# Retention chunk loop: order of score, transpose and copy work on TensorE, ScalarE and VectorE, and a regrouped cross-chunk state product

A Trainium2 kernel in raw Bass, reviewed for correctness before it was run.

## The reference

~~~python
import numpy as np
import jax
import jax.numpy as jnp
def _softmax(x, axis=-1):
    return jax.nn.softmax(x, axis=axis)
def _gelu(x):
    return jax.nn.gelu(x, approximate=True)
def _silu(x):
    return jax.nn.silu(x)
def _sigmoid(x):
    return jax.nn.sigmoid(x)
def _layernorm(x, axis=-1, eps=1e-05):
    m = jnp.mean(x, axis=axis, keepdims=True)
    v = jnp.var(x, axis=axis, keepdims=True)
    return (x - m) / jnp.sqrt(v + eps)
def _scatter_add(tgt, idx, src, axis=0):
    return tgt.at[idx].add(src)
def _segment_sum(src, seg, n):
    return jax.ops.segment_sum(src, seg, n)
kernel_name = 'mk_prb_d1_jaxref_r4_e9536c'
def setup_inputs(seed: int=0):
    np.random.seed(seed)
    _w = jnp.asarray
    def _L0_attn_setup():
        import jax, jax.numpy as jnp
        import numpy as np
        D_MODEL = 256
        N_HEADS = 16
        D_HEAD = D_MODEL // N_HEADS
        B, T = (2, 512)
        EPS = 1e-05
        key = jax.random.key(seed)
        ks = jax.random.split(key, 5)
        s = 1.0 / np.sqrt(D_MODEL)
        return {'x': jax.random.normal(ks[0], (B, T, D_MODEL), dtype=jnp.float32), 'W_q': jax.random.normal(ks[1], (D_MODEL, D_MODEL), dtype=jnp.float32) * s, 'W_k': jax.random.normal(ks[2], (D_MODEL, D_MODEL), dtype=jnp.float32) * s, 'W_v': jax.random.normal(ks[3], (D_MODEL, D_MODEL), dtype=jnp.float32) * s, 'W_o': jax.random.normal(ks[4], (D_MODEL, D_MODEL), dtype=jnp.float32) * s, 'gn_weight': jnp.ones((D_MODEL,), dtype=jnp.float32), 'gn_bias': jnp.zeros((D_MODEL,), dtype=jnp.float32)}
    _L0_attn_in = _L0_attn_setup()
    def _L0_ffn_setup():
        import jax, jax.numpy as jnp
        import numpy as np
        D, H, O, E, TOPK = (256, 1024, 256, 8, 2)
        B, L = (2, 512)
        ROUTE_SCALE = 1.0
        key = jax.random.key(seed)
        ks = jax.random.split(key, 7)
        gb = float(np.sqrt(6.0 / (E + D)))
        return {'x': jax.random.normal(ks[0], (B, L, D), dtype=jnp.float32), 'gate_w': jax.random.uniform(ks[1], (E, D), jnp.float32, -gb, gb), 'gate_b': jnp.zeros((E,), jnp.float32), 'w1': jax.random.normal(ks[2], (E, D, H), jnp.float32) * 0.02, 'b1': jnp.zeros((E, H), jnp.float32), 'w2': jax.random.normal(ks[3], (E, H, O), jnp.float32) * 0.02, 'b2': jnp.zeros((E, O), jnp.float32)}
    _L0_ffn_in = _L0_ffn_setup()
    _d = {'L0_attn_x': _L0_attn_in['x'], 'L0_attn_W_q': _L0_attn_in['W_q'], 'L0_attn_W_k': _L0_attn_in['W_k'], 'L0_attn_W_v': _L0_attn_in['W_v'], 'L0_attn_W_o': _L0_attn_in['W_o'], 'L0_attn_gn_weight': _L0_attn_in['gn_weight'], 'L0_attn_gn_bias': _L0_attn_in['gn_bias'], 'L0_ffn_gate_w': _L0_ffn_in['gate_w'], 'L0_ffn_gate_b': _L0_ffn_in['gate_b'], 'L0_ffn_w1': _L0_ffn_in['w1'], 'L0_ffn_b1': _L0_ffn_in['b1'], 'L0_ffn_w2': _L0_ffn_in['w2'], 'L0_ffn_b2': _L0_ffn_in['b2']}
    _x0 = _d['L0_attn_x']
    _d['L0_attn_x'] = jax.random.normal(jax.random.fold_in(jax.random.key(seed), 1), (4, 1024, 256), dtype=_x0.dtype)
    del _x0
    return _d
def reference(L0_attn_x, L0_attn_W_q, L0_attn_W_k, L0_attn_W_v, L0_attn_W_o, L0_attn_gn_weight, L0_attn_gn_bias, L0_ffn_gate_w, L0_ffn_gate_b, L0_ffn_w1, L0_ffn_b1, L0_ffn_w2, L0_ffn_b2):
    def _L0_attn_ref(x, W_q, W_k, W_v, W_o, gn_weight, gn_bias):
        import jax, jax.numpy as jnp
        import numpy as np
        D_MODEL = 256
        N_HEADS = 16
        D_HEAD = D_MODEL // N_HEADS
        B, T = (2, 512)
        EPS = 1e-05
        b, t, dm = x.shape
        h, dh = (N_HEADS, D_HEAD)
        gammas = 1.0 - 2.0 ** (-5.0 - jnp.arange(h, dtype=jnp.float32))
        q = (x @ W_q.T).reshape(b, t, h, dh)
        k = (x @ W_k.T).reshape(b, t, h, dh)
        v = (x @ W_v.T).reshape(b, t, h, dh)
        idx = jnp.arange(t)
        diff = idx[:, None] - idx[None, :]
        pow_ = jnp.maximum(diff, 0).astype(jnp.float32)
        decay = jnp.where(diff >= 0, gammas[:, None, None] ** pow_, 0.0)
        scale = jnp.sqrt(jnp.float32(dh))
        attn = jnp.einsum('bihd,bjhd->bhij', q, k) * decay[None] / scale
        y = jnp.einsum('bhij,bjhd->bihd', attn, v)
        mean = y.mean(axis=(1, 3), keepdims=True)
        var = y.var(axis=(1, 3), keepdims=True)
        yn = (y - mean) / jnp.sqrt(var + EPS)
        yn = yn.reshape(b, t, dm) * gn_weight + gn_bias
        return yn @ W_o.T
    def _L0_ffn_ref(x, gate_w, gate_b, w1, b1, w2, b2):
        import jax, jax.numpy as jnp
        import numpy as np
        D, H, O, E, TOPK = (256, 1024, 256, 8, 2)
        B, L = (2, 512)
        ROUTE_SCALE = 1.0
        Bb, Ll, Dd = x.shape
        N = Bb * Ll
        x_flat = x.reshape(N, Dd)
        logits = x_flat @ gate_w.T + gate_b
        probs = jax.nn.softmax(logits * ROUTE_SCALE, axis=-1)
        topk_vals, topk_idx = jax.lax.top_k(probs, TOPK)
        dense_gate = jnp.zeros((N, E), probs.dtype).at[jnp.arange(N)[:, None], topk_idx].set(topk_vals)
        h = jax.nn.relu(jnp.einsum('nd,edh->neh', x_flat, w1) + b1)
        y = jnp.einsum('neh,eho->neo', h, w2) + b2
        out_flat = jnp.einsum('ne,neo->no', dense_gate, y)
        return out_flat.reshape(Bb, Ll, O)
    x = L0_attn_x
    xn = _layernorm(x, axis=-1)
    x = x + _L0_attn_ref(xn, L0_attn_W_q, L0_attn_W_k, L0_attn_W_v, L0_attn_W_o, L0_attn_gn_weight, L0_attn_gn_bias) + _L0_ffn_ref(xn, L0_ffn_gate_w, L0_ffn_gate_b, L0_ffn_w1, L0_ffn_b1, L0_ffn_w2, L0_ffn_b2)
    return x
_drawn_inputs = setup_inputs
def setup_inputs(seed=0):
    import zlib
    import numpy as np
    out = dict(_drawn_inputs(seed))
    spreads = {'L0_attn_gn_weight': (1.0, 0.2),
     'L0_attn_gn_bias': (0.0, 0.1),
     'L0_ffn_gate_b': (0.0, 0.721),
     'L0_ffn_b1': (0.0, 0.474),
     'L0_ffn_b2': (0.0, 0.1)}
    factors = {}
    for name, (base, spread) in spreads.items():
        noise = np.random.default_rng([zlib.crc32(name.encode()), seed]).standard_normal(out[name].shape)
        drawn = base * np.exp(spread * noise) if base else spread * noise
        out[name] = jnp.asarray(drawn.astype(out[name].dtype))
    for name, factor in factors.items():
        out[name] = (out[name] * factor).astype(out[name].dtype)
    return out
~~~

## The kernel before

This version passed the check below.

Parts that the change does not touch are left out, as marked.

~~~python
from contextlib import ExitStack
import numpy as np
import concourse.bass as bass
from concourse import mybir
F32 = mybir.dt.float32
FR = mybir.dt.float32r
BF16 = mybir.dt.bfloat16
I32 = mybir.dt.int32
ALU = mybir.AluOpType
ACT = mybir.ActivationFunctionType
AX = mybir.AxisListType.X
P = 128
B, T, D = 4, 1024, 256
KC = D // P
NT = B * T // P
CB = T // P
H, DH = 16, 16
HP = P // DH
HB = 4
NB = H // HB
QH = 2
QR = QH * DH
E, F = 8, 1024
FC = F // P
SLOT = 256
SJ = SLOT // P
NS = (2 * NT * P - E) // SLOT + E
NK = NT * P // SLOT
EPS = 1e-5
GRP = 4
NG = NT // GRP
BIG = 1e30
W = D + 2
PASSES = ((0, 0), (0, 1), (1, 0))
def constants():
# ... lines 36 to 40 left out
    same = local[:, None] == local[None, :]
    decay = np.stack([same * (gam[c * HP + local] ** P)[:, None] for c in range(KC)], 1)
    keep = np.ones((P, NT + 1))
    keep[:, ::CB] = 0.0
    cols = {
# ... lines 46 to 52 left out
        "slot_rows": np.tile(np.arange(NK) * float(SLOT), (P, 1)),
        "slot_no": np.tile(np.arange(NS) * 1.0, (P, 1)),
        "pair_no": (np.arange(NT)[None, :, None] * P + i[:, None, None]).repeat(2, 2).reshape(P, -1) * 2.0
        + np.tile([0.0, 1.0], NT),
        "spare_no": 2.0 * NT * P + i[:, None] * SJ + np.arange(SJ)[None, :],
        "rank_low": np.tile(E - np.arange(E) * 1.0, (P, 1)),
# ... lines 59 to 73 left out
def within(n, count):
    return not isinstance(n, int) or 0 <= n < count
def wait(eng, sem, value):
    if isinstance(value, int) and value <= 0:
        return
    eng.wait_ge(sem, value)
def build(nc, where, x, wq_t, wkv_t, wo_t, gn, gate_t, gate_b, w1, w2, b1, b2, const, out):
    xs_rows = nc.dram_tensor("xs_rows", [NS * SLOT, W], F32).ap()
    pair_rows = nc.dram_tensor("pair_rows", [2 * NT * P + SLOT, D], F32).ap()
# ... lines 83 to 86 left out
    with ExitStack() as ctx:
        def sb(name, shape, dt=F32):
            return ctx.enter_context(nc.sbuf_tensor(name, shape, dt))
        def sem(name):
            return ctx.enter_context(nc.semaphore(name))
        class Arena:
            def __init__(self, name, words, dt):
                self.t, self.words, self.at = sb(name, [P, words], dt), words, 0
            def __call__(self, *dims):
                n = int(np.prod(dims))
                a = self.t[:, self.at:self.at + n]
                self.at += n
# ... lines 99 to 105 left out
        C = {k: cst[:, a:b] for k, (a, b) in where.items()}
# ... lines 107 to 155 left out
        fr.at = diag_at + 2 * KC * F
        kq_t = fr(2, 2, 2, KC * P)
        k_r = fr(2, 2, D)
        fr.at = diag_at + 4 * KC * F
        s_r = fr(2, 2, NB, HB * P)
        state_r = fr(2, KC * P)
        def v_part(par, part, g0=0, groups=NB):
            return bass.AP(v_wide.tensor, v_wide[:, par, g0, part * DH:part * DH + 1].offset,
# ... lines 164 to 199 left out
        ps = ctx.enter_context(nc.psum_tensor("ps", [P, 8, 512], F32))
        s = {}
        for name in (
# ... lines 203 to 206 left out
            "xc0 xc1 rc0 rc1 xt_psum xt_h xt_l kv_psum q_psum k_f k_h k_l v_f v_h v_l q_f kqt_psum kqt_h kqt_l q_diag0 q_diag1 "
            "s_psum s_f s_h s_l_pool s_l_dve y_psum across_done u_psum st_t st_f st_h st_l y_f yt_psum y_t y_stats "
            "fence scat0 scat1 r_zero "
            "gn_chain gn_avg_psum gn_var gn_std gn_ab yn_f yn_h yn_l o_psum x_res_in0 x_res_in1 x_res_in2 x_res_in3 "
# ... lines 211 to 217 left out
        def _(sp):
# ... lines 219 to 237 left out
            def queries_to_diagonal(n, par):
                wait(sp, s["s_psum"], NB * (n - 1))
                sp.wait_ge(s["kqt_h"], n + 1)
                sp.wait_ge(s["kqt_l"], n + 1)
                for h in range(HP):
                    r = slice(h * DH, (h + 1) * DH)
                    sp.dma_start(q_diag[r, par, :, :, h % QH * P:(h % QH + 1) * P].bitcast(F32).rearrange("p s c i -> p (s c) i"),
                                 kq_t[r, par, 1].bitcast(F32).rearrange("p s (c i) -> p (s c) i", c=KC)).then_inc(s[f"q_diag{par}"], 16)
            sp.wait_ge(s["ln_xn"], 1)
            tokens_stage(0, 0)
# ... lines 248 to 293 left out
            bias_load(0, 0)
            sp.wait_ge(s["s_l_pool"], NB // 2 * NT)
            sp.wait_ge(s["s_l_dve"], NB // 2 * NT)
            slot_load(1, 1)
            def slot_step(sl, par):
# ... lines 299 to 326 left out
        def _(pool):
            nc.gpsimd.memset(spare_rows[:], 0.0).then_inc(s["zeroed"], 1)
            nc.gpsimd.memset(state_r.bitcast(F32), 0.0).then_inc(s["r_zero"], 1)
            for par in range(2):
                nc.gpsimd.memset(q_diag[:, par].bitcast(F32), 0.0).then_inc(s["r_zero"], 1)
# ... lines 332 to 348 left out
            def step(i, par):
                if within(i, NT):
                    for g in (0, 2):
                        pool.wait_ge(s["s_h"], NB * i + g + 1)
                        wait(pool, s["y_psum"], i - 1)
                        nc.gpsimd.tensor_tensor(s_r[:, par, 1, g], s_f[:, g],
                                                s_r[:, par, 0, g].bitcast(F32), ALU.subtract).then_inc(s["s_l_pool"], 1)
                n, np_ = i + 1, 1 - par
                if within(n, NT):
                    pool.wait_ge(s["k_h"], n + 1)
                    nc.gpsimd.tensor_tensor(k_r[:, np_, 1], kq_f[:, np_, 0:D], k_r[:, np_, 0].bitcast(F32), ALU.subtract).then_inc(s["k_l"], 1)
                if within(i - 1, NT):
                    pool.wait_ge(s["st_h"], i)
                    nc.gpsimd.tensor_tensor(state_r[:, 1], state_f.rearrange("p c i -> p (c i)"),
                                            state_r[:, 0].bitcast(F32), ALU.subtract).then_inc(s["st_l"], 1)
                if within(i + 2, NT):
                    chunk_scatter(i + 2, par)
# ... lines 366 to 384 left out
            run_steps(pool, 0, NS + 1, 2, NS - 1, slot_step)
            for q in range(NT // 2):
                pool.wait_ge(s[f"pair_in{q % 4}"], q // 4 * 16 + 16)
                nc.gpsimd.tensor_tensor(y_pair[:, q % 4, :, 0], y_pair[:, q % 4, :, 0], y_pair[:, q % 4, :, 1], ALU.add).then_inc(s["y_sum"], 1)
        @block.scalar
        def _(act):
            def ln_std(g, par):
                act.wait_ge(s["ln_var"], g + 1)
                nc.scalar.activation(std[:, par], mean_var[:, par, :, 1], ACT.Sqrt, bias=eps_col[:, 0:1]).then_inc(s["ln_std"], 1)
            def ln_copies(g, par):
                wait(act, s["ln_logit_psum"], g - 1)
                for k in range(KC):
                    act.wait_ge(s["ln_t_psum"], KC * g + k + 1)
                    nc.scalar.activation(x_grp_t[:, par, k], ps[:, 2 * par + k, :], ACT.Copy).then_inc(s["ln_t_sb"], 1)
                act.wait_ge(s["ln_xg"], g + 1)
                nc.scalar.activation(xn[:, bass.ds(g * GRP, GRP), :], x_grp[:, par], ACT.Copy).then_inc(s["ln_xn"], 1)
            def ln_logit_copy(g, par):
                act.wait_ge(s["ln_logit_psum"], g + 1)
                wait(act, s["ln_back_psum"], g - 1)
                nc.scalar.activation(logit_t[:, par], ps[0:E, 4 + par, :], ACT.Copy).then_inc(s["ln_logit_t"], 1)
            def step(g, par):
                if within(g + 1, NG):
                    ln_std(g + 1, 1 - par)
                if within(g, NG):
                    ln_copies(g, par)
                if within(g - 1, NG):
                    ln_logit_copy(g - 1, 1 - par)
            def proj_weight_high(n):
                dst, name = ((wq, "wq_in"), (wkv, "wkv_in"), (wo, "wo_in"))[n]
                act.wait_ge(s[name], 16)
                nc.scalar.activation(dst[:].rearrange("p s k n -> p s (k n)")[:, 0], w_raw[n], ACT.Copy).then_inc(s["w_split_h"], 1)
            for g in range(-1, NG + 1):
                step(g, g % 2)
                if g >= NG - 3 and g < NG:
                    proj_weight_high(g - (NG - 3))
            def w_high(k, sl, par):
                raw, parts_ = ((w1_raw, w1_r), (w2_raw, w2_r))[k]
                act.wait_ge(s[f"w{k + 1}_in{par}"], (sl - par) * 8 + 16)
                wait(act, s["ys_psum"] if k else s["h_psum"], sl - 1 if k else FC // 2 * (sl - 1))
                nc.scalar.activation(parts_[par][:, 0], raw[par], ACT.Copy).then_inc(s[f"w{k + 1}_h"], 1)
            def score_high(i, par, g):
                act.wait_ge(s["s_f"], NB * i + g + 1)
                wait(act, s["y_psum"], i - 1)
                nc.scalar.activation(s_r[:, par, 0, g], s_f[:, g], ACT.Copy).then_inc(s["s_h"], 1)
            def chunk(i, par):
                n, np_ = i + 1, 1 - par
                if within(n, NT):
                    act.wait_ge(s["kqt_psum"], n + 1)
                    wait(act, s["across_done"], n - 1)
                    nc.scalar.activation(kq_t[:, np_, :, 0], ps[:, 5, :].rearrange("p (w n) -> p w n", w=2), ACT.Copy).then_inc(s["kqt_h"], 1)
                if within(i, NT):
                    score_high(i, par, 0)
                    score_high(i, par, 1)
                if within(i + 2, NT):
                    m = i + 2
                    act.wait_ge(s["xt_psum"], m + 1)
                    wait(act, s["q_psum"], m - 1)
                    nc.scalar.activation(xt[:, par, 0], ps[:, 4, 0:256], ACT.Copy).then_inc(s["xt_h"], 1)
                if within(i, NT):
                    score_high(i, par, 2)
                    score_high(i, par, 3)
                if isinstance(i, int) and i == -2:
                    act.wait_ge(s["r_zero"], 4)
                    act.wait_ge(s["route"], 1)
                    nc.scalar.activation(rt[2], rt[1], ACT.Exp).then_inc(s["route_exp"], 1)
                if isinstance(i, int) and i == NT - 1:
                    w_high(0, 0, 0)
                if within(n, NT):
                    act.wait_ge(s["k_f"], n + 1)
                    wait(act, s["u_psum"], n - 1)
                    nc.scalar.activation(k_r[:, np_, 0], kq_f[:, np_, 0:D], ACT.Copy).then_inc(s["k_h"], 1)
                if within(i - 1, NT):
                    act.wait_ge(s["st_f"], i + 1)
                    act.wait_ge(s["across_done"], i)
                    nc.scalar.activation(state_r[:, 0], state_f.rearrange("p c i -> p (c i)"), ACT.Copy).then_inc(s["st_h"], 1)
                if within(n, NT):
                    act.wait_ge(s["v_f"], n + 1)
                    wait(act, s["y_psum"], n - 1)
                    nc.scalar.activation(v_part(np_, 0), v_f[:, np_].rearrange("p (g h d) -> p g h d", g=NB, h=HB), ACT.Copy).then_inc(s["v_h"], 1)
                if within(i - 2, NT):
                    m = i - 2
                    act.wait_ge(s["yt_psum"], m + 1)
                    nc.scalar.activation(y_t[:, bass.ds(m, 1)].rearrange("p a c i -> p (a c i)"), ps[:, 6, 0:256], ACT.Copy).then_inc(s["y_t"], 1)
                if within(i + 2, NT):
                    m = i + 2
                    act.wait_ge(s["k_f"], m + 1)
                    wait(act, s["v_l"], m - 1)
                    nc.scalar.activation(v_f[:, par], ps[:, 4, D:2 * D], ACT.Copy).then_inc(s["v_f"], 1)
            run_steps(act, -2, NT, 4, 28, chunk)
            def xs_high(sl, par):
                act.wait_ge(s["xst_psum"], sl + 1)
                wait(act, s["h_psum"], FC // 2 * sl)
                nc.scalar.activation(xs_r[:, 0], ps[:, par, :], ACT.Copy).then_inc(s["xst_h"], 1)
            def hidden(sl, par, hp):
                m = sl * (FC // 2) + hp
                act.wait_ge(s["h_psum"], m + 1)
                wait(act, s["h_l"], m - 3)
                for o in range(2):
                    last = nc.scalar.activation(h_f[hp][:, o * SLOT:(o + 1) * SLOT], ps[:, 2 + hp, o * SLOT:(o + 1) * SLOT], ACT.Relu,
# ... lines 484 to 522 left out
                nc.scalar.activation(yn_r[:, par, 0].rearrange("p c (t i) -> p t c i", t=4), y_t[:, hb * 4:hb * 4 + 4],
                                     ACT.Copy).then_inc(s["yn_h"], 1)
            for hb in range(2 * B):
                norm_half(hb, hb % 2)
        @block.tensor
        def _(pe):
            pe.wait_ge(s["consts_in"], 16)
            pe.wait_ge(s["small_in"], 32)
            def parts(out_ap, lhs, rhs, start, stop, **kw):
                for n, (a, b) in enumerate(PASSES):
                    last = pe.matmul(out_ap, lhs(a), rhs(b), start=start and n == 0, stop=stop and n == 2, **kw)
                return last
            def ln_transposes(g, par):
                pe.wait_ge(s["ln_xg"], g + 1)
                wait(pe, s["ln_t_sb"], KC * (g - 1))
                for k in range(KC):
                    for t in range(GRP):
                        last = pe.transpose(ps[:, 2 * par + k, t * P:(t + 1) * P], x_grp[:, par, t, k * P:(k + 1) * P], ident)
                    last.then_inc(s["ln_t_psum"], 1)
            def ln_logits(g, par):
                pe.wait_ge(s["ln_t_sb"], KC * (g + 1))
                wait(pe, s["ln_logit_t"], g - 1)
                for k in range(KC):
                    last = pe.matmul(ps[0:E, 4 + par, :], gate_w[:, k, :], x_grp_t[:, par, k, :], start=(k == 0), stop=(k == KC - 1))
                last.then_inc(s["ln_logit_psum"], 1)
            def ln_back(g, par):
                pe.wait_ge(s["ln_logit_t"], g + 1)
                wait(pe, s["ln_logit"], g - 1)
                for t in range(GRP):
                    last = pe.transpose(ps[:, 6 + par, t * E:(t + 1) * E], logit_t[:, par, t * P:(t + 1) * P], ident[0:E, 0:E])
                last.then_inc(s["ln_back_psum"], 1)
            def ln_step(g, par):
                if within(g, NG):
                    ln_transposes(g, par)
                if within(g - 1, NG):
                    ln_logits(g - 1, 1 - par)
                if within(g - 2, NG):
                    ln_back(g - 2, par)
            for g in range(NG + 2):
                ln_step(g, g % 2)
            def x_transposes(n, par):
                pe.wait_ge(s[f"xc{par}"], (n - par) * 8 + 16)
                wait(pe, s["v_f"], n)
                for k in range(KC):
                    last = pe.transpose(ps[:, 4, k * P:(k + 1) * P], x_chunk[par][:, k * P:(k + 1) * P], ident)
                last.then_inc(s["xt_psum"], 1)
            def projections(n, par):
                pe.wait_ge(s["xt_h"], n + 1)
                pe.wait_ge(s["xt_l"], n + 1)
                for m, (a, b) in enumerate(PASSES):
                    for k in range(KC):
                        last = pe.matmul(ps[:, 4, :], xt[:, par, a, k * P:(k + 1) * P], wkv[:, b, k, :],
                                         start=(m == 0 and k == 0), stop=(m == 2 and k == KC - 1))
                last.then_inc(s["kv_psum"], 1)
                wait(pe, s["kqt_h"], n)
                wait(pe, s["kqt_l"], n)
                for m, (a, b) in enumerate(PASSES):
                    for k in range(KC):
                        last = pe.matmul(ps[:, 5, 0:D], xt[:, par, a, k * P:(k + 1) * P], wq[:, b, k, :],
                                         start=(m == 0 and k == 0), stop=(m == 2 and k == KC - 1))
                last.then_inc(s["q_psum"], 1)
            def kq_transposes(n, par):
                pe.wait_ge(s["k_f"], n + 1)
                pe.wait_ge(s["q_f"], n + 1)
                for c in range(2 * KC):
                    last = pe.transpose(ps[:, 5, c * P:(c + 1) * P], kq_f[:, par, c * P:(c + 1) * P], ident)
                last.then_inc(s["kqt_psum"], 1)
            def scores(n, par):
                pe.wait_ge(s["kqt_h"], n + 1)
                pe.wait_ge(s["kqt_l"], n + 1)
                pe.wait_ge(s[f"q_diag{par}"], (n - par) * 64 + 128)
                for c in range(KC):
                    for m, (a, b) in enumerate(PASSES):
                        for g in range(NB):
                            rows = slice(g * QR, (g + 1) * QR)
                            if c == 0 and m == 0:
                                wait(pe, s["s_f"], NB * (n - 1) + g + 1 if not isinstance(n, int) or n > 0 else 0)
                            last = pe.matmul(ps[:, g, c * QH * P:(c + 1) * QH * P], kq_t[rows, par, 0, a, c * P:(c + 1) * P],
                                             q_diag[rows, par, b, c], start=(m == 0), stop=(m == 2))
                            if c == KC - 1 and m == 2:
                                last.then_inc(s["s_psum"], 1)
            def across(n, par):
                wait(pe, s["st_h"], n)
                wait(pe, s["st_l"], n)
                wait(pe, s["y_f"], n)
                y_bank = ps[:, 7, :].rearrange("p (h s d) -> p h s d", h=H, s=2)
                for c in range(KC):
                    last = parts(y_bank[:, c * HP:(c + 1) * HP, 0], lambda a: kq_t[:, par, 1, a, c * P:(c + 1) * P],
                                 lambda b: state_r[:, b, c * P:(c + 1) * P], c == 0, False, skip_group_check=True)
                last.then_inc(s["across_done"], 1)
            def inside(n, par):
                pe.wait_ge(s["s_h"], NB * (n + 1))
                pe.wait_ge(s["s_l_pool"], 2 * (n + 1))
                pe.wait_ge(s["s_l_dve"], 2 * (n + 1))
                for h in range(H):
                    g, col = h % HP // QH, (h // HP * QH + h % QH) * P
                    for a in range(2):
                        last = pe.matmul(ps[:, 7, h // HB * P:(h // HB + 1) * P],
                                         s_r[:, par, a, g, col:col + P],
                                         v_wide[:, par, h // HB, h % HB * P:(h % HB + 1) * P], start=False,
                                         stop=(h == H - 1 and a == 1), skip_group_check=True)
                last.then_inc(s["y_psum"], 1)
            def state_sums(n, par):
                pe.wait_ge(s["k_h"], n + 1)
                pe.wait_ge(s["k_l"], n + 1)
                pe.wait_ge(s["v_h"], n + 1)
                pe.wait_ge(s["v_l"], n + 1)
                wait(pe, s["y_t"], n - 1)
                for c in range(KC):
                    last = parts(ps[:, 6, 256 + c * P:256 + (c + 1) * P], lambda a: k_r[:, par, a, c * P:(c + 1) * P],
                                 lambda b: v_part(par, b, c * HP // HB, HP // HB), c == 0, c == KC - 1, skip_group_check=True)
                last.then_inc(s["u_psum"], 1)
            def y_transposes(n, par):
                pe.wait_ge(s["y_f"], n + 1)
                wait(pe, s["y_t"], n)
                pe.wait_ge(s["st_t"], min(n + 2, NT) if isinstance(n, int) else n + 2)
                for c in range(KC):
                    last = pe.transpose(ps[:, 6, c * P:(c + 1) * P], y_f[:, par, c * P:(c + 1) * P], ident)
                last.then_inc(s["yt_psum"], 1)
            def chunk(i, par):
                if within(i + 1, NT):
                    kq_transposes(i + 1, 1 - par)
                if within(i, NT):
                    scores(i, par)
                if within(i + 2, NT):
                    x_transposes(i + 2, par)
                if within(i - 1, NT):
                    state_sums(i - 1, 1 - par)
                    inside(i - 1, 1 - par)
                if within(i - 2, NT):
                    y_transposes(i - 2, par)
                if within(i + 2, NT):
                    projections(i + 2, par)
                if within(i, NT):
                    across(i, par)
            pe.wait_ge(s["ln_logit"], NG)
            x_transposes(0, 0)
            pe.wait_ge(s["w_split_h"], 3)
            pe.wait_ge(s["w_split_l"], 3)
            projections(0, 0)
            pe.wait_ge(s["route_mask"], 1)
            pe.wait_ge(s["tables_done"], 3)
            for k in range(2):
                last = pe.matmul(ps[:, 6 + k, 0:NT * E], token_sets[:, k], mask_bf[:], start=True, stop=True)
            last.then_inc(s["route_psum"], 1)
            chunk(-1, 1)
            pe.wait_ge(s["rows_done"], 2)
            pe.wait_ge(s["r_zero"], 4)
            run_steps(pe, 0, NT, 4, 28, chunk)
            def slot_transposes(sl, par):
                pe.wait_ge(s[f"xs_in{par}"], (sl - par) * 8 + 16)
                wait(pe, s["xst_h"], sl - 1)
                wait(pe, s["xst_l"], sl - 1)
                for k in range(KC):
                    for j in range(SJ):
                        last = pe.transpose(ps[:, par, (k * SJ + j) * P:(k * SJ + j + 1) * P], xs[:, par, j, k * P:(k + 1) * P], ident)
                last.then_inc(s["xst_psum"], 1)
            def layer1(sl, par):
                pe.wait_ge(s["w1_h"], sl + 1)
                pe.wait_ge(s["w1_l"], sl + 1)
                pe.wait_ge(s["xst_h"], sl + 1)
                pe.wait_ge(s["xst_l"], sl + 1)
                for hp in range(FC // 2):
                    wait(pe, s["h_f"], (sl - 1) * (FC // 2) + hp + 1 if not isinstance(sl, int) or sl else 0)
                    for o in range(2):
                        for m, (a, b) in enumerate(PASSES):
                            for k in range(KC):
                                at = k * F + (2 * hp + o) * P
                                last = pe.matmul(ps[:, 2 + hp, o * SLOT:(o + 1) * SLOT], w1_r[par][:, a, at:at + P],
                                                 xs_r[:, b, k * SLOT:(k + 1) * SLOT],
                                                 start=(m == 0 and k == 0), stop=(m == 2 and k == KC - 1))
                    last.then_inc(s["h_psum"], 1)
            def layer2(sl, par):
                pe.wait_ge(s["w2_h"], sl + 1)
                pe.wait_ge(s["w2_l"], sl + 1)
                wait(pe, s["ys_sb"], sl - 1)
                for hc in range(FC):
                    if hc % 2 == 0:
                        pe.wait_ge(s["h_l"], sl * (FC // 2) + hc // 2 + 1)
                    for j in range(SJ):
                        at = hc * SLOT + j * P
                        last = parts(ps[:, 6 + par, j * D:(j + 1) * D], lambda a: h_r[:, a, at:at + P],
                                     lambda b: w2_r[par][:, b, hc * D:(hc + 1) * D], hc == 0 and j == 0, hc == FC - 1, skip_group_check=True)
                last.then_inc(s["ys_psum"], 1)
            def slot_step(sl, par):
                layer1(sl, par)
# ... lines 709 to 719 left out
            pe.matmul(ps[:, 6, 0:2 * B * KC], C["group_mean"], gn_t[:, 0:2].rearrange("p a b c -> p (a b c)"),
                      start=True, stop=True).then_inc(s["gn_avg_psum"], 1)
            pe.wait_ge(s["gn_chain"], 5)
            run_steps(pe, 2, NS, 2, NS - 1, slot_step)
            pe.wait_ge(s["ys_sb"], NS)
            def out_half(hb, par):
# ... lines 726 to 728 left out
                for t in range(4):
                    for m, (a, b) in enumerate(PASSES):
                        for k in range(KC):
                            last = pe.matmul(ps[:, par * 2 + t // 2, t % 2 * D:(t % 2 + 1) * D], yn_r[:, par, a, k, t * P:(t + 1) * P], wo[:, b, k, :],
                                             start=(m == 0 and k == 0 and t % 2 == 0), stop=(m == 2 and k == KC - 1), skip_group_check=True)
                last.then_inc(s["o_psum"], 1)
            run_steps(pe, 0, 2 * B, 2, 2 * B, out_half)
        @block.vector
        def _(dve):
# ... lines 738 to 782 left out
            V = nc.vector
# ... lines 784 to 827 left out
                chained(V.tensor_reduce(slots, rk[:], AX, ALU.add))
                chained(V.memset(ones_e, 1.0))
                chained(V.tensor_tensor_scan(slot_end, ones_e, slots, 0.0, ALU.mult, ALU.add))
                chained(V.tensor_tensor(base, slot_end, slots, ALU.subtract))
                chained(V.scalar_tensor_tensor(base, base, float(SLOT), before, ALU.mult, ALU.subtract))
            def rows_of_tokens():
                chained(V.tensor_tensor(upto, upto, by_expert, ALU.subtract))
                chained(V.tensor_tensor(upto, upto, base.unsqueeze(2).to_broadcast([P, E, NT]), ALU.add))
                chained(V.tensor_tensor(rest, ps[:, 7, 0:NT * E].rearrange("p (t e) -> p t e", t=NT),
                                        upto.rearrange("p e t -> p t e"), ALU.add))
                for k, onehot in enumerate((first, second)):
                    chained(V.tensor_tensor(tmp, rest, onehot, ALU.mult))
                    chained(V.tensor_reduce(rs[:, 4 + k], tmp, AX, ALU.add))
                    V.tensor_copy(rows2[:, :, k], rs[:, 4 + k]).then_inc(s["rows_done"], 1)
            def experts_of_slots():
                chained(V.tensor_tensor(rse, C["slot_no"].unsqueeze(2).to_broadcast([P, NS, E]),
                                        slot_end.unsqueeze(1).to_broadcast([P, NS, E]), ALU.is_ge))
                chained(V.tensor_reduce(slot_expert[:], rse, AX, ALU.add))
                chained(V.tensor_scalar(slot_expert[:], slot_expert[:], float(E - 1), None, ALU.min))
                V.tensor_copy(expert_of[:], slot_expert[:]).then_inc(s["route_done"], 1)
            def tokens_low(m, par):
                dve.wait_ge(s["xt_h"], m + 1)
                wait(dve, s["q_psum"], m - 1)
                V.tensor_tensor(xt[:, par, 1], ps[:, 4, 0:256], xt[:, par, 0].bitcast(F32), ALU.subtract).then_inc(s["xt_l"], 1)
            def keys_and_queries(m, par):
                dve.wait_ge(s["kv_psum"], m + 1)
                wait(dve, s["k_l"], m - 1)
                wait(dve, s["kqt_psum"], m - 1)
                V.tensor_tensor(kq_f[:, par, 0:D], ps[:, 4, 0:D], C["tab_k"], ALU.mult).then_inc(s["k_f"], 1)
                dve.wait_ge(s["q_psum"], m + 1)
                V.tensor_tensor(kq_f[:, par, D:2 * D], ps[:, 5, 0:D], C["tab_q"], ALU.mult).then_inc(s["q_f"], 1)
            def transposed_low(n, par):
                dve.wait_ge(s["kqt_h"], n + 1)
                wait(dve, s["across_done"], n - 1)
                V.tensor_tensor(kq_t[:, par, :, 1], ps[:, 5, :].rearrange("p (w n) -> p w n", w=2),
                                kq_t[:, par, :, 0].bitcast(F32), ALU.subtract).then_inc(s["kqt_l"], 1)
            def values_low(n, par):
                dve.wait_ge(s["v_h"], n + 1)
                V.tensor_tensor(v_part(par, 1), v_f[:, par].rearrange("p (g h d) -> p g h d", g=NB, h=HB),
                                v_part(par, 0).bitcast(F32), ALU.subtract).then_inc(s["v_l"], 1)
            def score_low(i, par, g):
                dve.wait_ge(s["s_h"], NB * i + g + 1)
                wait(dve, s["y_psum"], i - 1)
                V.tensor_tensor(s_r[:, par, 1, g], s_f[:, g], s_r[:, par, 0, g].bitcast(F32), ALU.subtract).then_inc(s["s_l_dve"], 1)
            def masked_scores(i, g):
                dve.wait_ge(s["s_psum"], NB * i + g + 1)
                if g % 2 == 0:
                    wait(dve, s["s_l_pool"], 2 * (i - 1) + g // 2 + 1 if not isinstance(i, int) or i > 0 else 0)
                V.tensor_tensor(s_f[:, g].rearrange("p (h i) -> p h i", h=HB), ps[:, g, :].rearrange("p (h i) -> p h i", h=HB),
                                C["causal"].unsqueeze(1).to_broadcast([P, HB, P]), ALU.mult).then_inc(s["s_f"], 1)
            def new_state(m):
                dve.wait_ge(s["u_psum"], m + 1)
                dve.wait_ge(s["st_f"], m + 1)
                V.tensor_tensor(state_t, ps[:, 6, 256:512].rearrange("p (c i) -> p c i", c=KC), state_f, ALU.add).then_inc(s["st_t"], 1)
                dve.wait_ge(s["st_t"], m + 1)
                wait(dve, s["st_h"], m)
                wait(dve, s["st_l"], m)
                V.scalar_tensor_tensor(state_f, state_t, C["keep"][:, bass.ds(m + 1, 1)], decay, ALU.mult, ALU.mult).then_inc(s["st_f"], 1)
            def output_stats(m):
                dve.wait_ge(s["y_t"], m + 1)
                for c in range(KC):
                    V.bn_stats(y_stats[:, c, bass.ds(m, 1)].rearrange("p a k -> p (a k)"),
                               y_t[:, bass.ds(m, 1), c].rearrange("p a i -> p (a i)")).then_inc(s["y_stats"], 1)
            def output_sum(m, par):
                dve.wait_ge(s["y_psum"], m + 1)
                wait(dve, s["yt_psum"], m - 1)
                V.tensor_reduce(y_f[:, par].rearrange("p (h d) -> p h d", h=H),
                                ps[:, 7, :].rearrange("p (h s d) -> p h d s", h=H, s=2), AX, ALU.add).then_inc(s["y_f"], 1)
            def chunk(i, par):
                if within(i + 1, NT):
                    transposed_low(i + 1, 1 - par)
                if within(i, NT):
                    for g in range(NB):
                        masked_scores(i, g)
                if within(i + 2, NT):
                    tokens_low(i + 2, par)
                if within(i, NT):
                    score_low(i, par, 1)
                if within(i - 1, NT):
                    new_state(i - 1)
                if within(i, NT):
                    score_low(i, par, 3)
                if within(i - 3, NT):
                    output_stats(i - 3)
                if within(i - 1, NT):
                    output_sum(i - 1, 1 - par)
                if within(i + 1, NT):
                    values_low(i + 1, 1 - par)
                if within(i + 2, NT):
                    keys_and_queries(i + 2, par)
            shifted_logits()
            tokens_low(0, 0)
            first_expert()
            second_expert()
            keys_and_queries(0, 0)
            slots_of_experts()
            transposed_low(0, 0)
            gate_values()
            tokens_low(1, 1)
            rows_of_tokens()
            values_low(0, 0)
            keys_and_queries(1, 1)
            experts_of_slots()
            dve.wait_ge(s["ln_xn"], NG)
            V.memset(state_f, 0.0).then_inc(s["st_f"], 1)
            run_steps(dve, 0, NT, 4, 28, chunk)
            def xs_low(sl, par):
                dve.wait_ge(s["xst_h"], sl + 1)
                wait(dve, s["h_psum"], FC // 2 * sl)
                V.tensor_tensor(xs_r[:, 1], ps[:, par, :], xs_r[:, 0].bitcast(F32), ALU.subtract).then_inc(s["xst_l"], 1)
            def ys_gated(sl, par):
                dve.wait_ge(s["ys_psum"], sl + 1)
                dve.wait_ge(s[f"bias_in{par}"], (sl - par) * 16 + 32)
                wait(dve, s["pairs_out"], 32 * sl)
                V.tensor_tensor(ys.rearrange("p (j d) -> p j d", j=SJ), ps[:, 6 + par, :].rearrange("p (j d) -> p j d", j=SJ),
                                b2_slot[:, par].unsqueeze(1).to_broadcast([P, SJ, D]), ALU.add).then_inc(s["ys_sum"], 1)
                dve.wait_ge(s["ys_sum"], sl + 1)
                dve.wait_ge(s["pair_slot"], sl + 1)
                for j in range(SJ):
                    last = V.tensor_scalar(ys[:, j * D:(j + 1) * D], ys[:, j * D:(j + 1) * D], gate_slot[:, par, j:j + 1], None, ALU.mult)
                last.then_inc(s["ys_sb"], 1)
            def pair_copy(sl, par):
                dve.wait_ge(s[f"xs_in{par}"], (sl - par) * 8 + 16)
                wait(dve, s["pairs_out"], 32 * (sl - 1))
                V.tensor_copy(gate_slot[:, par], xs[:, par, :, D + 1])
                V.tensor_copy(pair_slot[:, par], xs[:, par, :, D]).then_inc(s["pair_slot"], 1)
# ... lines 954 to 1025 left out
def kernel(L0_attn_x, L0_attn_W_q, L0_attn_W_k, L0_attn_W_v, L0_attn_W_o, L0_attn_gn_weight, L0_attn_gn_bias,
# ... lines 1027 to 1046 left out
    arrays = {k: np.ascontiguousarray(v) for k, v in arrays.items()}
    nc = bacc.Bacc("TRN2", target_bir_lowering=False, num_devices=1)
    args = {k: nc.dram_tensor(k, v.shape, mybir.dt.from_np(v.dtype), kind="ExternalInput").ap() for k, v in arrays.items()}
    out = nc.dram_tensor("out", (B, T, D), F32, kind="ExternalOutput").ap()
# ... lines 1051 to 1054 left out
~~~

## The change

The change shortens the critical path of the per-chunk attention loop. Each engine now starts on the scores of chunk i before it turns to the transposed keys and queries of chunk i+1. The cross-chunk product sends the high and low halves of the state through one 256-column matmul into the two column halves of each head, which `output_sum` already adds, so each feature block needs two matmuls instead of three. The projection and state-update helpers are split into smaller functions, and `masked_scores` gains an explicit wait for the reader of the odd score groups.

~~~diff
--- before.py
+++ after.py
@@ -427,15 +427,15 @@
                 wait(act, s["y_psum"], i - 1)
                 nc.scalar.activation(s_r[:, par, 0, g], s_f[:, g], ACT.Copy).then_inc(s["s_h"], 1)
             def chunk(i, par):
                 n, np_ = i + 1, 1 - par
+                if within(i, NT):
+                    score_high(i, par, 0)
+                    score_high(i, par, 1)
                 if within(n, NT):
                     act.wait_ge(s["kqt_psum"], n + 1)
                     wait(act, s["across_done"], n - 1)
                     nc.scalar.activation(kq_t[:, np_, :, 0], ps[:, 5, :].rearrange("p (w n) -> p w n", w=2), ACT.Copy).then_inc(s["kqt_h"], 1)
-                if within(i, NT):
-                    score_high(i, par, 0)
-                    score_high(i, par, 1)
                 if within(i + 2, NT):
                     m = i + 2
                     act.wait_ge(s["xt_psum"], m + 1)
                     wait(act, s["q_psum"], m - 1)
@@ -565,16 +565,17 @@
                 wait(pe, s["v_f"], n)
                 for k in range(KC):
                     last = pe.transpose(ps[:, 4, k * P:(k + 1) * P], x_chunk[par][:, k * P:(k + 1) * P], ident)
                 last.then_inc(s["xt_psum"], 1)
-            def projections(n, par):
+            def key_value_projection(n, par):
                 pe.wait_ge(s["xt_h"], n + 1)
                 pe.wait_ge(s["xt_l"], n + 1)
                 for m, (a, b) in enumerate(PASSES):
                     for k in range(KC):
                         last = pe.matmul(ps[:, 4, :], xt[:, par, a, k * P:(k + 1) * P], wkv[:, b, k, :],
                                          start=(m == 0 and k == 0), stop=(m == 2 and k == KC - 1))
                 last.then_inc(s["kv_psum"], 1)
+            def query_projection(n, par):
                 wait(pe, s["kqt_h"], n)
                 wait(pe, s["kqt_l"], n)
                 for m, (a, b) in enumerate(PASSES):
                     for k in range(KC):
@@ -606,10 +607,13 @@
                 wait(pe, s["st_l"], n)
                 wait(pe, s["y_f"], n)
                 y_bank = ps[:, 7, :].rearrange("p (h s d) -> p h s d", h=H, s=2)
                 for c in range(KC):
-                    last = parts(y_bank[:, c * HP:(c + 1) * HP, 0], lambda a: kq_t[:, par, 1, a, c * P:(c + 1) * P],
-                                 lambda b: state_r[:, b, c * P:(c + 1) * P], c == 0, False, skip_group_check=True)
+                    heads = y_bank[:, c * HP:(c + 1) * HP]
+                    both = state_r[:, :, c * P:(c + 1) * P].rearrange("p s (h d) -> p h s d", h=HP)
+                    pe.matmul(heads, kq_t[:, par, 1, 0, c * P:(c + 1) * P], both, start=(c == 0), stop=False, skip_group_check=True)
+                    last = pe.matmul(heads[:, :, 0], kq_t[:, par, 1, 1, c * P:(c + 1) * P], state_r[:, 0, c * P:(c + 1) * P],
+                                     start=False, stop=False, skip_group_check=True)
                 last.then_inc(s["across_done"], 1)
             def inside(n, par):
                 pe.wait_ge(s["s_h"], NB * (n + 1))
                 pe.wait_ge(s["s_l_pool"], 2 * (n + 1))
@@ -639,28 +643,30 @@
                 for c in range(KC):
                     last = pe.transpose(ps[:, 6, c * P:(c + 1) * P], y_f[:, par, c * P:(c + 1) * P], ident)
                 last.then_inc(s["yt_psum"], 1)
             def chunk(i, par):
+                if within(i, NT):
+                    scores(i, par)
                 if within(i + 1, NT):
                     kq_transposes(i + 1, 1 - par)
-                if within(i, NT):
-                    scores(i, par)
                 if within(i + 2, NT):
                     x_transposes(i + 2, par)
                 if within(i - 1, NT):
                     state_sums(i - 1, 1 - par)
                     inside(i - 1, 1 - par)
                 if within(i - 2, NT):
                     y_transposes(i - 2, par)
                 if within(i + 2, NT):
-                    projections(i + 2, par)
+                    key_value_projection(i + 2, par)
+                    query_projection(i + 2, par)
                 if within(i, NT):
                     across(i, par)
             pe.wait_ge(s["ln_logit"], NG)
             x_transposes(0, 0)
             pe.wait_ge(s["w_split_h"], 3)
             pe.wait_ge(s["w_split_l"], 3)
-            projections(0, 0)
+            key_value_projection(0, 0)
+            query_projection(0, 0)
             pe.wait_ge(s["route_mask"], 1)
             pe.wait_ge(s["tables_done"], 3)
             for k in range(2):
                 last = pe.matmul(ps[:, 6 + k, 0:NT * E], token_sets[:, k], mask_bf[:], start=True, stop=True)
@@ -870,16 +876,17 @@
                 wait(dve, s["y_psum"], i - 1)
                 V.tensor_tensor(s_r[:, par, 1, g], s_f[:, g], s_r[:, par, 0, g].bitcast(F32), ALU.subtract).then_inc(s["s_l_dve"], 1)
             def masked_scores(i, g):
                 dve.wait_ge(s["s_psum"], NB * i + g + 1)
-                if g % 2 == 0:
-                    wait(dve, s["s_l_pool"], 2 * (i - 1) + g // 2 + 1 if not isinstance(i, int) or i > 0 else 0)
+                low = s["s_l_pool"] if g % 2 == 0 else s["s_l_dve"]
+                wait(dve, low, 2 * (i - 1) + g // 2 + 1 if not isinstance(i, int) or i > 0 else 0)
                 V.tensor_tensor(s_f[:, g].rearrange("p (h i) -> p h i", h=HB), ps[:, g, :].rearrange("p (h i) -> p h i", h=HB),
                                 C["causal"].unsqueeze(1).to_broadcast([P, HB, P]), ALU.mult).then_inc(s["s_f"], 1)
-            def new_state(m):
+            def state_sum(m):
                 dve.wait_ge(s["u_psum"], m + 1)
                 dve.wait_ge(s["st_f"], m + 1)
                 V.tensor_tensor(state_t, ps[:, 6, 256:512].rearrange("p (c i) -> p c i", c=KC), state_f, ALU.add).then_inc(s["st_t"], 1)
+            def new_state(m):
                 dve.wait_ge(s["st_t"], m + 1)
                 wait(dve, s["st_h"], m)
                 wait(dve, s["st_l"], m)
                 V.scalar_tensor_tensor(state_f, state_t, C["keep"][:, bass.ds(m + 1, 1)], decay, ALU.mult, ALU.mult).then_inc(s["st_f"], 1)
@@ -893,18 +900,19 @@
                 wait(dve, s["yt_psum"], m - 1)
                 V.tensor_reduce(y_f[:, par].rearrange("p (h d) -> p h d", h=H),
                                 ps[:, 7, :].rearrange("p (h s d) -> p h d s", h=H, s=2), AX, ALU.add).then_inc(s["y_f"], 1)
             def chunk(i, par):
-                if within(i + 1, NT):
-                    transposed_low(i + 1, 1 - par)
                 if within(i, NT):
                     for g in range(NB):
                         masked_scores(i, g)
+                if within(i + 1, NT):
+                    transposed_low(i + 1, 1 - par)
                 if within(i + 2, NT):
                     tokens_low(i + 2, par)
                 if within(i, NT):
                     score_low(i, par, 1)
                 if within(i - 1, NT):
+                    state_sum(i - 1)
                     new_state(i - 1)
                 if within(i, NT):
                     score_low(i, par, 3)
                 if within(i - 3, NT):
~~~

## The check

The check is the build for the chip, then a run in the instruction-level simulator with its race detector on. The run must end, and the outputs must be finite and agree with the reference within bounds. The ways it can end:

A. it passes
B. a data race: two accesses to the same memory (SBUF, PSUM or DRAM) that nothing orders, a PSUM bank conflict among them
C. a semaphore race: a wait that different increments can meet, or an increment or clear that is not ordered with a wait and can change what the wait sees
D. deadlock or hang: instructions wait on each other for ever, whether the build finds the cycle, the simulator stops, or the run times out
E. NaN or inf turns up in an output or on the way
F. wrong values: finite, but they differ from the reference by more than the check allows
G. a read of memory that was never written or still holds another tile's data, or an access out of bounds
H. the build refuses the kernel: no space, an operand or instruction that the hardware rules do not allow, or a check of the builder such as low-precision accumulation
I. the chip stops the program with an error

## The review, before the run

**Written bits and values in `across` (bank 7).** `heads` covers 8×2×16 = 256 columns, and `both` is [P, 8, 2, 16] over `state_r`, so the sizes agree.
- With c=0, `start=(c == 0)` clears the bits of the whole bank and writes columns 0–255. The second matmul adds q_low·S_high into the s=0 columns.
- With c=1, columns 256–511 still have clear bits, so the first matmul overwrites and the second adds.
- `inside` uses `start=False` throughout. It now adds to s=1 columns that hold q_high·S_low, where it used to overwrite clear ones.
- `output_sum` reduces over s, so the total is the same three products as `PASSES`.
- No column is added to before it has been written in this group. The Trainium skill's PSUM page gives the bank-wide clear, and the old c=1 path relied on it too.

**Operand legality.** The moving operand has three free dims with steps 16, 256 and 1. `state_sums` already streams `v_part` with three free dims in the same dtype. The output is contiguous, and 256 columns fit one bank. `heads[:, :, 0]` is the old output pattern.

**Guards on `across`.** The waits on `st_h`, `st_l` and `y_f` are unchanged. `across_done` is still raised once per chunk by the last matmul. The ScalarE write of `state_r` waits for `across_done` ≥ i, and the Pool write follows `st_h`.

**`s_f` reuse.** `masked_scores(i, g)` overwrites what `score_low(i-1, g)` or Pool read.
- For g=1 the wait is `s_l_dve` ≥ 2(i-1)+1, and for g=3 it is 2(i-1)+2. Trip i-1 raises the count to 2i, so both are met and neither is early.
- Each low pass waited for `s_h`, so ScalarE's read of `s_f` is covered as well. At i=0 the value is 0 and the wait is skipped.

**Cycle search, trip i.**
- `scores(i)` needs `kqt_h`/`kqt_l` ≥ i+1 and `s_f` from trip i-1, plus the `q_diag` DMA of chunk i. That DMA needs `kqt_h`/`kqt_l` ≥ i+1 and `s_psum` ≥ 4(i-1).
- VectorE's `masked_scores(i)` follows, then ScalarE's `score_high(i,0)` and `score_high(i,1)`.
- `kq_transposes(i+1)` needs `k_f`/`q_f` ≥ i+2, raised at the end of VectorE's trip i-1. The `kqt_h` copy and then `transposed_low` follow it.
- `y_transposes(i-2)` needs `st_t` ≥ i from `state_sum(i-1)`. That waits on `u_psum` from earlier in the same PE trip, and `xt_h` ≥ i+3 comes from an `x_transposes` that also ran earlier.
- `query_projection(i+2)` needs `kqt_l` ≥ i+2, and VectorE reaches that without needing it. `across(i)` needs `st_h` ≥ i and `y_f` ≥ i, both earlier in trip i.
- No edge points backwards.

**Start-up.** PE's `chunk(-1, 1)` skips `scores` and still does `kq_transposes(0)`. VectorE's prologue needs only ScalarE trips -2 and -1, so `score_high(0,0)` at the head of ScalarE's trip 0 closes no loop.

**Banks.**
- Banks 0–3 are rewritten only after `s_f` ≥ 4(i-1)+g+1.
- Bank 4 is rewritten after `v_f`, and `k_f` is already observed in `kq_transposes`.
- Bank 5 passes PE → ScalarE → VectorE → PE through `kqt_psum`, `kqt_h` and `kqt_l`.
- Bank 6 keeps its `st_t` and `y_t` waits.

**`kq_t` and `s_r`.** ScalarE writes `kq_t[np_]` after `across_done` ≥ i. That follows `scores(i-1)`, which waited for the DMA and for `kqt_l`. `score_high` keeps its `y_psum` ≥ i-1 wait for `s_r[par]`, so it does not lean on the copy that used to precede it.

**Overlaid weights.** `w_high(0, 0, 0)` at i = NT-1 still follows `score_high` 2 and 3, hence `s_f` = 128 and all scores done.

**Split helpers.** `key_value_projection`/`query_projection` and `state_sum`/`new_state` are called back to back with the same waits.

Least trust: the wide output in `across`, both for its access pattern and for writing the s=1 columns before `inside`.

A 89%, B 4%, C 1%, D 2%, E 0.5%, F 1.5%, G 0.5%, H 1.3%, I 0.2%

Forecast: A.

## The result

The version passed the check. It also gave the right result on a Trainium2 chip.

## An earlier try

An earlier version of this change failed with a data race:

~~~text
RaceCondition: Single-core race (core 0)
WRITE(arena_f) without proper synchronization with prior op READ(arena_f) which is DVE instruction #178, but this WRITE is only synchronized with DVE instructions through #177.
Prior Instruction I-4209 : DVE TensorTensor wait:S[s_h]>=2 out=[dt.float32r@arena_r_set+15872:[[22016, 128], [1, 512]]] in=[dt.float32@arena_f_set+2048:[[12352, 128], [1, 512]], dt.float32@arena_r_set+13824:[[22016, 128], [1, 512]]] op=AluOpType.subtract  update:S[s_l_dve]++1
Current Instruction I-4224 : DVE TensorTensor wait:S[s_psum]>=6 out=[dt.float32@arena_f_set+2048:[[12352, 128], [1, 512]]] in=[dt.float32@ps_set+512:[[4096, 128], [1, 512]], dt.float32@cst_set+128:[[1314, 128], [0, 4], [1, 128]]] op=AluOpType.mult  update:S[s_f]++1
~~~

From that version to this one:

~~~diff
--- before.py
+++ after.py
@@ -871,20 +871,20 @@
                 dve.wait_ge(s["v_h"], n + 1)
                 V.tensor_tensor(v_part(par, 1), v_f[:, par].rearrange("p (g h d) -> p g h d", g=NB, h=HB),
                                 v_part(par, 0).bitcast(F32), ALU.subtract).then_inc(s["v_l"], 1)
             def score_low(i, par, g):
                 dve.wait_ge(s["s_h"], NB * i + g + 1)
                 wait(dve, s["y_psum"], i - 1)
                 V.tensor_tensor(s_r[:, par, 1, g], s_f[:, g], s_r[:, par, 0, g].bitcast(F32), ALU.subtract).then_inc(s["s_l_dve"], 1)
             def masked_scores(i, g):
                 dve.wait_ge(s["s_psum"], NB * i + g + 1)
-                if g % 2 == 0:
-                    wait(dve, s["s_l_pool"], 2 * (i - 1) + g // 2 + 1 if not isinstance(i, int) or i > 0 else 0)
+                low = s["s_l_pool"] if g % 2 == 0 else s["s_l_dve"]
+                wait(dve, low, 2 * (i - 1) + g // 2 + 1 if not isinstance(i, int) or i > 0 else 0)
                 V.tensor_tensor(s_f[:, g].rearrange("p (h i) -> p h i", h=HB), ps[:, g, :].rearrange("p (h i) -> p h i", h=HB),
                                 C["causal"].unsqueeze(1).to_broadcast([P, HB, P]), ALU.mult).then_inc(s["s_f"], 1)
             def state_sum(m):
                 dve.wait_ge(s["u_psum"], m + 1)
                 dve.wait_ge(s["st_f"], m + 1)
                 V.tensor_tensor(state_t, ps[:, 6, 256:512].rearrange("p (c i) -> p c i", c=KC), state_f, ALU.add).then_inc(s["st_t"], 1)
             def new_state(m):
                 dve.wait_ge(s["st_t"], m + 1)
                 wait(dve, s["st_h"], m)
~~~

## Which parts matter

Each of these was run through the same check:

- the change without its part at lines 431 to 437 (from `if within(n, NT):`) of the kernel before: passed the check
- the change without its part at lines 610 to 646 (from `last = parts(y_bank[:, c * HP:(c + 1) * HP, 0], lambda a: kq_t[:, par,`) of the kernel before: passed the check

## Why

**Reuse of `s_f`, odd groups.** The earlier try decides this one.
- In its report `s_h>=2` can only be `NB * i + g + 1` with i=0, g=1, so the prior read is `score_low(0, 0, 1)`. `s_psum>=6` gives i=1, g=1, so the write is `masked_scores(1, 1)`.
- In the version before, `masked_scores` did not wait for that read directly. An edge came through other engines: `kq_transposes(i+1)` waited for `k_f` and `q_f` ≥ i+2, which VectorE raises at the end of its trip i-1, after both `score_low` calls. PE ran `scores(i)` after that, so `s_psum` carried the edge. VectorE's `transposed_low(i+1)`, then first in its trip, received it as well through `kqt_h`.
- With `scores(i)` first on PE and `masked_scores(i, g)` first on VectorE, both routes come too late. From i=2 on another edge remains: `across(i-1)` at the end of PE's previous trip waits for `y_f` ≥ i-1, which `output_sum(i-2)` raises in VectorE's trip i-1 after both `score_low` calls. At i=1 that wait has the value 0 and is skipped, so trip 1 is left without an edge. By `scores(1)`, the latest VectorE work that PE has seen in trip 0 is `tokens_low(2, 0)`, through `xt_l` ≥ 3 in the key-value projection of trip 0. It stands directly before `score_low(0, 0, 1)` in VectorE's code, which fits "through #177" against a read at #178.
- The new line `low = s["s_l_pool"] if g % 2 == 0 else s["s_l_dve"]` restores the order. For g=1 it waits for 2(i-1)+1 and for g=3 for 2(i-1)+2. `score_low(i-1, …, 1)` and then `score_low(i-1, …, 3)` reach those counts in that order.
- With the old wait on the even groups alone, the check reports the race shown. A value one trip later would make VectorE wait for a `score_low` further down its own queue, which is a hang (not run).

**`across` in bank 7.**
- The matmul with `start=(c == 0)` clears the bank's written bits once and writes columns 0–255. The c=1 matmul finds clear bits in columns 256–511 and overwrites there.
- q_low·S_high then adds to the s=0 halves. `inside` adds to both halves, and `output_sum` reduces over s. The three products of `PASSES` are therefore each counted once.
- `wait(pe, s["y_f"], n)` keeps the clear behind the previous read of the bank.
- A `start=True` at c=1 as well would clear the bits of columns 0–255, so the next write there, one from `inside`, would replace the sum instead of adding (not run).

**`kq_t` and bank 5.**
- ScalarE's copy still waits `across_done` ≥ n-1. On PE, `across(n-2)` follows `scores(n-2)`, which had waited for the `q_diag` DMA that reads the same buffer.
- Bank 5 passes on through `kqt_psum`, `kqt_h` and `kqt_l`, and those waits are unchanged.

**ScalarE order.** `score_high` carries its own waits, `s_f` and `y_psum` ≥ i-1. `inside(i-2)` had waited for both low passes, so `y_psum` covers every reader of the `s_r` slot. The change without the ScalarE reorder also passed, so either order is free of a cycle under the new PE and VectorE orders.

**What is not settled.**
- The run without the part at lines 610 to 646 restores both the three-pass `across` and the old PE order. It passed, but it does not test the wide matmul and the PE reorder apart from each other.
- The earlier report stops at g=1. That g=3 would have raced too is read from the code (not run).
- No speed was shown for any version.

## On a chip

The chip run of this version gave the right result, so the wide accumulation in `across` is confirmed there for those inputs. One right result does not prove the ordering on every timing, and the earlier try was not shown on a chip. The Trainium skill's PSUM page says that a mistake with the written bits raises no error and shows only in the numbers, and on the printed code the bits follow the rules that page gives.

## The review in hindsight

The forecast was right. The deciding step was the count "For g=1 the wait is `s_l_dve` ≥ 2(i-1)+1, and for g=3 it is 2(i-1)+2", together with the remark that each low pass had waited for `s_h`. The earlier try shows that this wait is what separates a pass from a race.

There is one real weakness. The review checked that the wait is met and correct, but not why it had become necessary. Following `k_f`/`q_f` through `kq_transposes(i+1)` into `s_psum` in the old PE order would have shown that the reorder removed the edge that ordered the odd groups of `s_f` at i=1, where `across(0)` skips the `y_f` wait that covers later trips. With that in hand, "Least trust" would have gone to the reordered queues, where the edges that arrive only through other engines needed recounting. It went to the wide output in `across`, which the review had already closed correctly through the bank-wide clear and the sum over s.

## What to carry to other kernels

When work is moved within an engine's queue, list what each semaphore used to imply through earlier waits on the engine that raises it. A buffer can be protected only by such an indirect edge, and moving one step ahead of another can remove it with no wait line deleted.

This includes an engine that overwrites what it read itself: the race detector rejected an overwrite by VectorE that no semaphore ordered behind VectorE's own read. Give the reuse a direct wait on each reader that no other wait orders before it. Where the reader is the waiter's own engine, check that the value is reached by earlier work in that queue. Check the first trips apart, because waits whose value is 0 are skipped there.
